# A change to a kernel

A Trainium2 kernel in raw Bass. Each change is traced through the code before it is run; then its result is given, and at the end why.

## The inputs

From the reference program:

~~~python
kernel_name = 'mk_flamingo_gated_d1_seqx_r2_65f1e9'
~~~

The reference program's inputs, by name, type and shape:

~~~text
x: float32 [8, 512, 512]
ctx_1024: float32 [8, 512, 512]
g_xattn: float32 [1]
g_ffn: float32 [1]
L0_xattn_w_igate: float32 [4, 1536]
L0_xattn_b_igate: float32 [4]
L0_xattn_w_fgate: float32 [4, 1536]
L0_xattn_b_fgate: float32 [4]
L0_xattn_ln_weight: float32 [512]
L0_ffn_Wg: float32 [8, 512]
L0_ffn_W1: float32 [8, 512, 2048]
L0_ffn_b1: float32 [8, 2048]
L0_ffn_W2: float32 [8, 2048, 512]
L0_ffn_b2: float32 [8, 512]
~~~

## The kernel

This version passes the check below. Parts that the changes do not touch are left out, as marked.

~~~python
from contextlib import ExitStack
import concourse.bass as bass
from concourse import mybir
F32 = mybir.dt.float32
F32R = mybir.dt.float32r
I32 = mybir.dt.int32
ALU = mybir.AluOpType
ACT = mybir.ActivationFunctionType
AX = mybir.AxisListType
P = 128
B, S, D = 8, 512, 512
NH = 4
DH = D // NH
ST = S // P
KT = D // P
E = 8
HID = 2048
HT = HID // P
TOK = B * S
# ... lines 20 to 23 left out
RT = 2 * -(-CAP // (2 * HI))
CT = 3
NC = HI // CT
CW = CT * RT
assert HI == CT * NC and CW <= 512 and CAP <= HI * RT
PAD = P
NQ = TOPK * TT
LN_EPS = 1e-5
# ... lines 32 to 38 stand in the diff
ROUND = 1.5 * 2 ** 23
START = 3
class Chain:
    def __init__(self, engine, signal, turn=0, per_turn=0):
        self.engine, self.sem, self.turn, self.per_turn, self.n = engine, signal, turn, per_turn, 0
    def __call__(self, ins):
        self.n += 1
        ins.then_inc(self.sem, 1)
        self.engine.wait_ge(self.sem, self.turn * self.per_turn + self.n)
    def closed(self):
        assert self.n == self.per_turn, (self.sem, self.n)
def build(nc, x, ctx_in, g_xattn, g_ffn, w_ig, b_ig, w_fg, b_fg, ln_w, w_router, w1, b1, w2, b2, out):
# ... lines 51 to 57 stand in the diff
    with stack:
        def sb(name, shape, dt=F32, where=stack):
            return where.enter_context(nc.sbuf_tensor(name, shape, dt))
        def sem(name):
            return stack.enter_context(nc.semaphore(name))
        PS = stack.enter_context(nc.psum_tensor("PS", [P, 8, 512], F32))
        ident = sb("ident", [P, P])
# ... lines 65 to 67 left out
        a_mem = ExitStack()
        ones = sb("ones", [P, S], F32, a_mem)
# ... lines 70 to 79 left out
        base = sb("base", [P, NQ, E], F32, a_mem)
        rb = sb("rb", [P, 8, NQ], F32, a_mem)
        row_f = sb("row_f", [P, E * HI], F32, a_mem)
        b_mem = a_mem.enter_context(ExitStack())
        one_lo = sb("one_lo", [P, 2, QG, P], F32, b_mem)
        one_hi = sb("one_hi", [P, 2, QG, E * HI], F32, b_mem)
# ... lines 86 to 105 stand in the diff
        heads = [sb(f"heads{p}", [P, ST, NH, VW], F32, a_mem) for p in range(2)]
        x_back = sb("x_back", [P, ST, D], F32, a_mem)
        xn = sb("xn", [P, ST, D], F32, a_mem)
        xnT = sb("xnT", [P, KT, S], F32, a_mem)
        x_front = sb("x_front", [P, ST, D], F32, a_mem)
        qn = sb("qn", [P, ST, D], F32, a_mem)
        vs = [sb(f"vs{p}", [P, ST, NH, VW], F32, a_mem) for p in range(2)]
        setup_mem = a_mem.enter_context(ExitStack())
        wload = sb("wload", [GR, 3 * D], F32, setup_mem)
        rload = sb("rload", [E, D], F32, setup_mem)
        bload = sb("bload", [E * HT, P], F32, setup_mem)
        setup_mem.close()
# ... lines 118 to 124 stand in the diff
        h_raw = sb("h_raw", [P, 3, CW])
        h_hi = sb("h_hi", [P, 3, CW], F32R)
        h_lo = sb("h_lo", [P, 3, CW], F32R)
        y_out = sb("y_out", [P, CT, D])
# ... lines 129 to 137 left out
        const_in = sem("const_in")
# ... lines 139 to 142 left out
        v_setup = sem("v_setup")
# ... lines 144 to 147 left out
        seed_made = [sem(f"seed_made{k}") for k in range(3)]
        q_made = sem("q_made")
        front_turned = sem("front_turned")
        front_copied = sem("front_copied")
# ... lines 152 to 166 stand in the diff
        scores_made = sem("scores_made")
        scored = sem("scored")
        head_summed = sem("head_summed")
        head_copied = sem("head_copied")
# ... lines 171 to 210 left out
        weight_copied = sem("weight_copied")
        V, A, G, T = nc.vector, nc.scalar, nc.gpsimd, nc.tensor
        N_CONST = 9
# ... lines 214 to 220 stand in the diff
        SCORE_ORDER = [0, 1, 3, 2]
        MADE = [1, 3, 3, 4]
        READ = [-3, -1, -1, 0]
        NEEDED = [1, 2, 4, 4]
        score_ps = [PS[:, SCORE, 0:S], PS[:, SCORE + 1, 0:S - P], PS[:, SCORE + 2, 0:S - 2 * P],
                    PS[:, SCORE + 1, S - P:S]]
        def near(b, step):
            return (b[0], b[1] + step)
        def at(b, each, more):
            return b[0] * (2 * each) + (b[1] * each + more)
        def at_own(b, each, more):
            return b[0] * each + (b[1] // 2 * each + more)
        def number(b):
            return b[0] * 2 + b[1]
        EARLY, MIDDLE = range(0, HT // 2), range(HT // 2, HT - 4)
        LATE = range(HT - 4, HT)
        LAST_BATCH = (0, B - 1)
        def one_hot(out, width, which):
            return nc.vector.tensor_tensor(out, iota_p[:, 0:width].rearrange("p (o c) -> p o c", o=1).to_broadcast([P, QG, width]),
                                           which.rearrange("p (q o) -> p q o", o=1).to_broadcast([P, QG, width]), ALU.is_equal)
        def times_value(ops, g, a):
            value = rb[:, 6 + a, g * QG:(g + 1) * QG].rearrange("p (q o) -> p q o", o=1).to_broadcast([P, QG, E * HI])
            return ops.tensor_tensor(hi_vals[:, g % 2, :, a, :], one_hi[:, g % 2, :, :], value, ALU.mult)
        def there(b):
            return not isinstance(b[0], int) or 0 <= b[1] < B
        YB, HB, XB = 0, 3, 6
# ... lines 247 to 256 left out
        def wait_past(eng, signal, value):
            if not isinstance(value, int) or value > 0:
                eng.wait_ge(signal, value)
        def wait_apart(eng, signal, value):
            if isinstance(value, int):
                return wait_past(eng, signal, value)
            eng.wait_ge(signal, value)
            eng.sem_inc(passed, 1)
# ... lines 265 to 272 left out
        def raw_w1(j):
            return raw[:, (j // 2) % 2, 0:2 * D].rearrange("p (k c) -> p k c", k=KT)[:, :, (j % 2) * P:(j % 2 + 1) * P]
# ... lines 275 to 278 left out
        def _(sp):
            def load_front(b):
                wait_apart(sp, q_made, at(b, 4, 0))
                sp.dma_start(x_front[:, :, :], x_rows[number(b)]).then_inc(x_front_in, 16)
            def load_ctx(b):
                p = b[1] % 2
                wait_apart(sp, head_summed, at(b, 4, -4))
                for t in range(ST):
                    sp.dma_start(vs[p][:, t, :, 0:DH], ctx_rows[number(b), t]).then_inc(ctx_in_sb[p], 16)
# ... lines 288 to 301 stand in the diff
            def store_xn(b):
                wait_apart(sp, xn_made, at(b, 1, 1))
                sp.dma_start(xn_rows[number(b)], xn[:, :, :]).then_inc(xn_stored, 16)
            def slot(b):
                ahead, front, back = near(b, 2), near(b, 1), near(b, -1)
                if there(front):
                    load_ctx(front)
                if there(ahead):
                    load_front(ahead)
                if there(back):
# ... lines 312 to 326 stand in the diff
            sp.dma_start(tanh_f[:, :], g_ffn.partition_broadcast(P)).then_inc(const_in, 16)
            sp.dma_start(gvec[:, :], ln_w.partition_broadcast(P)).then_inc(const_in, 16)
            sp.dma_start(xn_dram[TOK:TOK + PAD, :], zeros[:, :]).then_inc(xn_stored, 16)
            sp.dma_start(out[TOK:TOK + PAD, :], zeros[:, :]).then_inc(x1_stored, 16)
            for b in range(-1, 2):
                slot((0, b))
            with sp.Fori(0, (B - 4) // 2) as i:
                slot((i, 2))
                slot((i, 3))
            for b in range(B - 2, B):
                slot((0, b))
            def load_weights(e, g, wait):
                if wait is not None:
                    wait_apart(sp, w_ready, wait)
                sp.dma_start(raw[:, g % 2, 0:2 * D].rearrange("p (k c) -> p k c", k=KT),
                             w1[e].rearrange("(k p) n -> p k n", p=P)[:, :, 2 * g * P:(2 * g + 2) * P]).then_inc(raw_in[g % 2], 16)
                sp.dma_start(raw[:, g % 2, 2 * D:4 * D].rearrange("p (j n) -> p j n", j=2),
# ... lines 344 to 350 left out
            def load_b2(e):
                wait_apart(sp, y_taken, START + e * HI)
                sp.dma_start(b2_row[:, :], b2[e].partition_broadcast(P)).then_inc(b2_in, 16)
            with sp.Fori(0, E - 1) as e:
# ... lines 355 to 358 left out
            sp.wait_ge(y_added, 16 * HI * E)
            sp.wait_ge(x1_stored, 16 * (B + 1))
            sp.wait_ge(xn_stored, 16 * (B + 1))
            sp.wait_ge(const_in, 16 * N_CONST)
        @block.gpsimd
# ... lines 364 to 370 stand in the diff
            G.affine_select(out=ident[:, :], in_=ones[:, 0:P], compare_op=ALU.is_equal, fill=0.0, base=0,
                            pattern=[[-1, P]], channel_multiplier=1).then_inc(pool_const, 1)
            for p in range(2):
# ... lines 374 to 380 stand in the diff
                   allow_small_or_imprecise_dtypes=True)
            G.iota(token[:, :].rearrange("p (k t) -> p k t", k=TOPK), pattern=[[0, TOPK], [P, TT]], base=-TOK,
                   channel_multiplier=1, allow_small_or_imprecise_dtypes=True)
            G.iota(pad_row[:, :], pattern=[[0, 1]], base=TOK, channel_multiplier=1,
                   allow_small_or_imprecise_dtypes=True).then_inc(pool_const, 1)
            def mask(b, h):
                wait_apart(pool, decay_made, at(b, 4, h + 1))
                diag = decay[h % 2][:, :, :].rearrange("p t s -> p (t s)")
                diag = bass.AP(diag.tensor, diag.offset, [list(diag.ap[0]), [S + P, ST], [1, P]])
                G.affine_select(out=diag, in_=diag, compare_op=ALU.is_ge, fill=0.0, base=0,
                                pattern=[[0, ST], [1, P]], channel_multiplier=-1).then_inc(decay_masked, 1)
            def slot(b):
                if there(b):
                    for h in range(NH):
# ... lines 395 to 397 left out
            with pool.Fori(0, (B - 4) // 2) as i:
                slot((i, 2))
                slot((i, 3))
            for b in range(B - 2, B):
                slot((0, b))
            def first_rests(tiles):
                for j in tiles:
                    pool.wait_ge(w_upper, j + 1)
                    G.tensor_tensor(w_lo[:, w_at(j), 0:D].rearrange("p (k c) -> p k c", k=KT), raw_w1(j),
                                    w_hi[:, w_at(j), 0:D].bitcast(F32).rearrange("p (k c) -> p k c", k=KT), ALU.subtract)
                    G.tensor_tensor(w_lo[:, w_at(j), D:2 * D], raw_w2(j), w_hi[:, w_at(j), D:2 * D].bitcast(F32), ALU.subtract)\
# ... lines 409 to 411 left out
            for g in range(NQ // QG):
                pool.wait_ge(one_hi_made, g + 1)
                times_value(G, g, 0).then_inc(rows_spread, 1)
            pool.wait_ge(table_made, 2)
            pool.wait_ge(xn_stored, 16 * (B + 1))
            pool.wait_ge(x1_stored, 16 * (B + 1))
            pool.wait_ge(const_in, 16 * N_CONST)
            def gather(rows, ring, free):
                if free is not None:
                    wait_apart(pool, rows_turned, free)
                G.indirect_dma_start(out=gathered[0:RT, ring, :], out_offset=None, in_=xn_dram[:, :],
                                     in_offset=bass.IndirectOffsetOnAxis(ap=rows[0:RT, :], axis=0)
                                     ).then_inc(row_in[ring], 16)
            def add_rows(e, u, ordered=True):
# ... lines 426 to 428 left out
                G.indirect_dma_start(out=out[:, :], out_offset=bass.IndirectOffsetOnAxis(ap=rows_add[u % CT][0:RT, :], axis=0),
                                     in_=y_out[0:RT, u % CT, :], in_offset=None, compute_op=ALU.add,
# ... lines 431 to 434 left out
            def expert(e, last):
# ... lines 436 to 438 left out
                G.tensor_copy(rows_turn[:, 0:turns], slot_row[:, bass.ds(e * HI + CT, turns)]).then_inc(turn_rows_copied, 1)
# ... lines 440 to 447 left out
                pool.sem_inc(rows_free, 1)
# ... lines 449 to 452 left out
        def _(pe):
            pe.wait_ge(const_in, 16 * N_CONST)
            pe.wait_ge(pool_const, 4)
            for k in range(3 * KT):
                T.transpose(PS[:, 0, k * GR:(k + 1) * GR], wload[:, k * P:(k + 1) * P], ident[0:GR, 0:GR])
            for k in range(KT):
                T.transpose(PS[:, 1, k * E:(k + 1) * E], rload[:, k * P:(k + 1) * P], ident[0:E, 0:E])
            T.transpose(PS[:, 2, 0:P], bload[:, :], ident[:, :]).then_inc(weights_turned, 1)
            pe.wait_ge(consts_ready, 1)
            def turn_front(b, pos):
# ... lines 463 to 465 left out
                elif t == 0:
                    pe.wait_ge(ctx_in_sb[p], at_own(b, 64, 64))
# ... lines 468 to 470 left out
                for k in range(KT):
                    rows = qn[:, t, k * P:(k + 1) * P] if pos < ST else vs[p][:, t, k, 0:DH]
                    ins = T.transpose(PS[:, TURN + pos % 2, k * P:(k + 1) * P], rows, ident[:, :])
                ins.then_inc(front_turned, 1)
# ... lines 475 to 493 stand in the diff
                    wait_past(pe, scored, at(b, 16, 4 * h + READ[place]))
                    T.matmul(score_ps[t], kT[p][:, h, t * P:(t + 1) * P], qT[p][:, h, t * P:S],
                             start=True, stop=True).then_inc(scores_made, 1)
            def outputs(b, h):
                p = b[1] % 2
                wait_past(pe, head_copied, at(b, 4, h))
                for s in range(ST):
                    pe.wait_ge(scored, at(b, 16, 4 * h + NEEDED[s]))
                    for t in range(s + 1):
                        ins = T.matmul(head_ps[:, s, 0:DH + 1], decay[h % 2][:, t, s * P:(s + 1) * P],
                                       vs[p][:, t, h, 0:DH + 1], start=(t == 0), stop=(t == s))
                ins.then_inc(head_summed, 1)
            def columns_before(b, more):
                return min(b[1] + more, B) if isinstance(b[0], int) else at(b, 1, more)
# ... lines 508 to 514 stand in the diff
                    ins = T.transpose(back_ps(t, spread)[:, k * P:(k + 1) * P], xn[:, t, k * P:(k + 1) * P], ident[:, :])
                ins.then_inc(back_turned, 1)
            def router_products(b):
                pe.wait_ge(back_copied, START + at(b, 4, 4))
                pe.wait_ge(front_copied, min(b[1] + 4, B) * 8 if isinstance(b[0], int) else at(b, 8, 32))
                pe.wait_ge(logits_copied, START + at(b, 1, 0))
                for k in range(KT):
                    ins = T.matmul(PS[0:E, TURN + 1, :], wrouter[:, k, :], xnT[:, k, :], start=(k == 0), stop=(k == KT - 1))
                ins.then_inc(router_summed, 1)
            def turn_logits(b):
                wait_apart(pe, router_copied, at(b, 1, 1))
                for t in range(ST):
                    ins = T.transpose(logit_ps[:, t, :], logit_rows[:, t * P:(t + 1) * P], ident[0:E, 0:E])
                ins.then_inc(logits_made, 1)
            def slot(b):
                front, last = near(b, 1), near(b, -2)
                def turns(kind, *positions):
                    for t in positions:
                        if kind == "q" and there(front):
                            turn_front(front, t)
                        if kind == "ctx" and there(front):
                            turn_front(front, ST + t)
                        if kind == "x1" and there(last):
# ... lines 538 to 550 left out
                if there(b):
                    outputs(b, 0)
                turns("ctx", 0, 1, 2, 3)
                if there(front):
# ... lines 555 to 561 stand in the diff
                    scores(b, 3)
                    outputs(b, 2)
# ... lines 564 to 570 stand in the diff
                    scores(front, 0)
            for b in range(-2, 2):
                slot((0, b))
            with pe.Fori(0, (B - 4) // 2) as i:
                slot((i, 2))
                slot((i, 3))
            for b in range(B - 2, B + 2):
# ... lines 578 to 580 left out
            T.matmul(PS[:, 0, :], upper[:, :], flat, start=True, stop=True)
            T.matmul(PS[:, 1, :], ones[:, 0:P], flat, start=True, stop=True).then_inc(ranks_made, 1)
            for q in range(NQ):
# ... lines 584 to 586 left out
                T.matmul(PS[:, 2, 0:2 * E * HI], one_lo[:, q // QG % 2, q % QG, :], hi_vals[:, q // QG % 2, q % QG, :, :].rearrange("p a h -> p (a h)"),
                         start=(q == 0), stop=(q == NQ - 1)).then_inc(onehot_used, 1)
            def turn_rows(t, bank, landed, copied):
# ... lines 590 to 592 left out
                for k in range(KT):
                    ins = T.transpose(PS[:, XB + bank, k * P:k * P + RT], gathered[0:RT, t, k * P:(k + 1) * P], ident[0:RT, 0:RT])
                ins.then_inc(rows_turned, 1)
# ... lines 596 to 598 left out
            def first_layer(e, n):
# ... lines 600 to 606 left out
                for k in range(KT):
                    for a, (w, v) in enumerate(((w_hi, x_hi), (w_hi, x_lo), (w_lo, x_hi))):
                        ins = T.matmul(PS[:, HB + n % 3, 0:CW], w[:, w_at(j), k * P:(k + 1) * P], v[:, c, k, :],
                                       start=(k == 0 and a == 0), stop=(k == KT - 1 and a == 2))
                ins.then_inc(h_summed, 1)
            def expert(e, last):
                def second_layer(n):
                    c, j = divmod(n, HT)
                    pe.wait_ge(h_split, e * STEPS + (n + 1))
                    for t in range(CT):
                        if j == 0:
                            pe.wait_ge(y_taken, START + e * HI + (CT * (c - 1) + t + 1))
                        for a, (h, w) in enumerate(((h_hi, w_hi), (h_hi, w_lo), (h_lo, w_hi))):
                            ins = T.matmul(PS[0:RT, YB + t, :], h[:, n % 3, t * RT:(t + 1) * RT], w[:, w_at(j), D:2 * D],
                                           start=(j == 0 and a == 0), stop=(j == HT - 1 and a == 2))
                        if j == HT - 1:
                            ins.then_inc(y_tile, 1)
                    if j < HT - 1:
                        ins.then_inc(y_step, 1)
# ... lines 626 to 637 left out
        def _(act):
            def seed(kind, b, chain):
                n = (ST, ST * NH, ST)[kind]
                act.wait_ge(var_made[kind], at(b, 1, 1))
                chain(A.activation(small[kind][:, 3, 0:n], small[kind][:, 2, 0:n], ACT.Ln))
                A.activation(small[kind][:, 3, 0:n], small[kind][:, 3, 0:n], ACT.Exp, scale=-0.5).then_inc(seed_made[kind], 1)
            def copy_front(b, pos):
                dst = (qT, kT)[pos // ST][b[1] % 2][:, :, (pos % ST) * P:(pos % ST + 1) * P]
                act.wait_ge(front_turned, at(b, 8, pos + 1))
                if pos == 0:
                    wait_past(act, head_summed, at(b, 4, -4))
                A.copy(dst, PS[:, TURN + pos % 2, :].rearrange("p (k c) -> p k c", k=KT)).then_inc(front_copied, 1)
            def softplus(b, chain):
# ... lines 651 to 669 stand in the diff
                A.copy(heads[b[1] % 2][:, :, h, 0:DH + 1], head_ps[:, :, 0:DH + 1]).then_inc(head_copied, 1)
            def copy_back(b, t, spread):
                act.wait_ge(back_turned, START + at(b, 4, t + 1))
                if t == 0:
                    act.wait_ge(logits_made, START + at(b, 1, 0))
                A.copy(xnT[:, :, t * P:(t + 1) * P], back_ps(t, spread).rearrange("p (k c) -> p k c", k=KT)).then_inc(back_copied, 1)
            def copy_router(b):
                act.wait_ge(router_summed, at(b, 1, 1))
                act.wait_ge(logits_made, START + at(b, 1, 0))
                A.copy(logit_rows[:, :], PS[0:E, TURN + 1, :]).then_inc(router_copied, 1)
            def slot(b, chain):
                ahead, front, back, last = near(b, 2), near(b, 1), near(b, -1), near(b, -2)
                def copies(kind, *positions):
                    for t in positions:
                        if kind == "q" and there(front):
                            copy_front(front, t)
                        if kind == "ctx" and there(front):
                            copy_front(front, ST + t)
                        if kind == "x1" and there(last):
# ... lines 689 to 697 left out
                    exponentials(b, 1)
                copies("x1", 2, 3)
                if there(b):
                    copy_head(b, 0)
# ... lines 702 to 708 stand in the diff
                    softplus(front, chain)
                if there(b):
                    copy_head(b, 1)
# ... lines 712 to 719 left out
                if there(front):
                    exponentials(front, 0)
            fixed = Chain(act, a_setup)
            A.preload_act_table_set("natural_log_exp_and_others")
            slot((0, -2), fixed)
            act.wait_ge(const_in, 16 * N_CONST)
            A.activation(tanh_x[:, :], tanh_x[:, :], ACT.Tanh)
            A.activation(tanh_f[:, :], tanh_f[:, :], ACT.Tanh).then_inc(tanh_made, 1)
            A.preload_act_table_set("natural_log_exp_and_others")
            for b in range(-1, 2):
                slot((0, b), fixed)
            with act.Fori(0, (B - 4) // 2) as i:
# ... lines 732 to 735 left out
            for b in range(B - 2, B):
                slot((0, b), fixed)
            def upper_x(c, t, bank, turned):
                act.wait_ge(rows_turned, turned)
                A.copy(x_hi[:, c, :, t * RT:(t + 1) * RT],
                       PS[:, XB + bank, :].rearrange("p (k c) -> p k c", k=KT)[:, :, 0:RT]).then_inc(x_upper, 1)
            def upper_w(j, raw_arrived, free=None):
# ... lines 743 to 747 left out
                A.copy(w_hi[:, w_at(j), 0:D].rearrange("p (k c) -> p k c", k=KT), raw_w1(j))
                A.copy(w_hi[:, w_at(j), D:2 * D], raw_w2(j)).then_inc(w_upper, 1)
# ... lines 750 to 752 left out
            act.wait_ge(head_summed, NH * B)
# ... lines 754 to 764 left out
            A.activation(prob[:, :, :], prob[:, :, :], ACT.Exp).then_inc(b_exp, 1)
            first_w(EARLY[6:])
            act.wait_ge(x1_stored, 16 * (B + 1))
            act.wait_ge(xn_stored, 16 * (B + 1))
            act.wait_ge(logits_copied, START + B)
# ... lines 770 to 774 left out
            def hidden(e, n):
                if n % STEPS == 0:
                    if n > 0:
                        act.wait_ge(h_upper, e * STEPS + n)
                    A.copy(b1_now[:, :], b1_all[:, bass.ds(e * HT + n // STEPS * HT, HT)]).then_inc(b1_copied, 1)
# ... lines 780 to 783 left out
                A.activation(h_raw[:, n % 3, :], PS[:, HB + n % 3, 0:CW], ACT.Gelu, bias=b1_now[:, n % HT:n % HT + 1])
                A.activation(h_hi[:, n % 3, :], PS[:, HB + n % 3, 0:CW], ACT.Gelu,
                             bias=b1_now[:, n % HT:n % HT + 1]).then_inc(h_upper, 1)
# ... lines 787 to 799 left out
            with act.Fori(0, E - 1) as e:
                expert(e, False)
            expert(E - 1, True)
# ... lines 803 to 809 stand in the diff
                chain(V.tensor_tensor(w, y, v, ALU.mult))
                chain(V.tensor_tensor(w, w, y, ALU.mult))
                chain(V.tensor_scalar(w, w, -0.5, 1.5, ALU.mult, ALU.add))
                chain(V.tensor_tensor(y, y, w, ALU.mult))
            def row_stats(kind, src, chain):
                for t in range(ST):
                    ins = V.bn_stats(stats[kind][:, t, :], src[:, t, :])
                chain(ins)
                dve.sem_inc(passed, 1)
                mv = small[kind][:, 0:2, 0:ST].rearrange("p a t -> p t a")
                for t in range(ST):
                    ins = V.bn_aggr(mv[:, t, :], stats[kind][:, t, :])
                chain(ins)
                V.tensor_scalar(small[kind][:, 2, 0:ST], small[kind][:, 1, 0:ST], LN_EPS, None, ALU.add).then_inc(var_made[kind], 1)
            def normalise(kind, t, dst, src):
                return V.tensor_scalar(dst[:, t, :], src[:, t, :], small[kind][:, 0, t:t + 1], small[kind][:, 3, t:t + 1],
                                       ALU.subtract, ALU.mult)
# ... lines 827 to 829 left out
            def front_norm(b, chain):
                newton(0, b, ST, chain)
                wait_past(dve, front_turned, at(b, 8, -4))
                for t in range(ST):
# ... lines 834 to 861 stand in the diff
                    dve.wait_ge(scores_made, at(b, 16, 4 * h + MADE[place]))
                    d = decay[h % 2][:, t, t * P:S]
                    V.scalar_tensor_tensor(d, score_ps[t], SCORE_SCALE, d, ALU.mult, ALU.mult).then_inc(scored, 1)
            NHT = ST * NH
            def head_plane(k):
                return small[1][:, k, :]
            def back_stats(b, chain):
                hs, st = heads[b[1] % 2], stats[1]
                dve.wait_ge(head_copied, at(b, 4, 4))
                for t in range(ST):
                    for h in range(NH):
                        ins = V.bn_stats(st[:, t * NH + h, :], hs[:, t, h, 0:DH])
                chain(ins)
                dve.wait_ge(expneg_made, at(b, 1, 1))
                sums = hs[:, :, :, DH]
                r = head_plane(5).rearrange("p (t h) -> p t h", t=ST)
                V.scalar_tensor_tensor(r, sums, -1.0, sums, ALU.mult, ALU.max)
                V.tensor_tensor(head_plane(6), st[:, :, 1], st[:, :, 4], ALU.add)
                V.tensor_tensor(head_plane(7), st[:, :, 1], st[:, :, 4], ALU.subtract)
                chain(V.tensor_tensor(head_plane(8), st[:, :, 2], st[:, :, 5], ALU.add))
                V.tensor_tensor(r, r, expneg[b[1] % 2][:, :, :], ALU.max)
                V.tensor_scalar(head_plane(6), head_plane(6), 0.5, None, ALU.mult)
                chain(V.scalar_tensor_tensor(head_plane(7), head_plane(7), 0.25, head_plane(7), ALU.mult, ALU.mult))
                V.tensor_scalar(head_plane(5), head_plane(5), NORM_EPS, None, ALU.add)
                chain(V.scalar_tensor_tensor(head_plane(7), head_plane(8), 1.0 / DH, head_plane(7), ALU.mult, ALU.add))
                chain(V.reciprocal(head_plane(5), head_plane(5)))
                chain(V.tensor_tensor(head_plane(7), head_plane(7), head_plane(5), ALU.mult))
                chain(V.tensor_tensor(head_plane(7), head_plane(7), head_plane(5), ALU.mult))
                V.tensor_scalar(head_plane(2), head_plane(7), LN_EPS, None, ALU.add).then_inc(var_made[1], 1)
            def back_norm(b, chain):
                hs = heads[b[1] % 2]
                newton(1, b, NHT, chain)
                chain(V.tensor_tensor(head_plane(9), head_plane(3), head_plane(5), ALU.mult))
                for t in range(ST):
                    for h in range(NH):
                        k = t * NH + h
                        ins = V.scalar_tensor_tensor(hs[:, t, h, 0:DH], hs[:, t, h, 0:DH], small[1][:, 6, k:k + 1],
                                                     gvec[:, h * DH:(h + 1) * DH], ALU.subtract, ALU.mult)
                chain(ins)
            def residual(b):
                hs = heads[b[1] % 2]
                dve.wait_ge(x_back_in, at(b, 16, 16))
                for t in range(ST):
                    for h in range(NH):
                        k = t * NH + h
                        mine = x_back[:, t, h * DH:(h + 1) * DH]
                        ins = V.scalar_tensor_tensor(mine, hs[:, t, h, 0:DH], small[1][:, 9, k:k + 1], mine, ALU.mult, ALU.add)
                ins.then_inc(x1_made, 1)
# ... lines 910 to 912 left out
            def second_norm(b, chain):
# ... lines 914 to 916 left out
                for t in range(ST):
                    ins = normalise(2, t, xn, x_back)
                ins.then_inc(xn_made, 1)
# ... lines 920 to 923 left out
            def slot(b, chain):
                ahead, front, back, last = near(b, 2), near(b, 1), near(b, -1), near(b, -2)
# ... lines 926 to 931 left out
                if there(b):
                    weigh(b, 1)
                if there(back):
# ... lines 935 to 953 stand in the diff
                    copy_logits(last)
            slot((0, -2), link)
            dve.wait_ge(weights_turned, 1)
            wt = PS[:, 0, 0:3 * KT * GR].rearrange("p (k g) -> p k g", g=GR)
            link(V.tensor_copy(wgate[:, :, :], wt[:, 0:2 * KT, :]))
            link(V.tensor_tensor(wgate[:, KT:2 * KT, :], wgate[:, KT:2 * KT, :], wt[:, 2 * KT:3 * KT, :], ALU.add))
            link(V.tensor_copy(wrouter[:, :, :], PS[:, 1, 0:KT * E].rearrange("p (k e) -> p k e", e=E)))
            link(V.tensor_copy(b1_all[:, :], PS[:, 2, 0:P]))
            dve.wait_ge(tanh_made, 1)
            link(V.tensor_scalar(gvec[:, :], gvec[:, :], 1.0, tanh_x[:, 0:1], ALU.add, ALU.mult))
            dve.sem_inc(consts_ready, 1)
# ... lines 965 to 967 left out
            with dve.Fori(0, (B - 4) // 2) as i:
                chain = Chain(dve, v_chain, i, 2 * V_SLOT)
# ... lines 970 to 972 left out
            for b in range(B - 2, B):
# ... lines 974 to 983 left out
            dve.wait_ge(logits_copied, START + B)
            def over_e(v, n):
                return v.rearrange("p (q o) -> p q o", o=1).to_broadcast([P, n, E])
            link(V.tensor_reduce(rb[:, 1, 0:TT], logits[:, :, :], AX.X, ALU.max))
            V.tensor_tensor(prob[:, :, :], logits[:, :, :], over_e(rb[:, 1, 0:TT], TT), ALU.subtract).then_inc(b_sub, 1)
            dve.wait_ge(b_exp, 1)
            link(V.tensor_reduce(rb[:, 1, 0:TT], prob[:, :, :], AX.X, ALU.add))
            link(V.reciprocal(rb[:, 1, 0:TT], rb[:, 1, 0:TT]))
            link(V.tensor_tensor(prob[:, :, :], prob[:, :, :], over_e(rb[:, 1, 0:TT], TT), ALU.mult))
            for k in range(TOPK):
# ... lines 994 to 997 left out
                link(V.tensor_tensor(work[:, q0:q1, :], work[:, q0:q1, :], first, ALU.mult))
                link(V.tensor_reduce(rb[:, 2, q0:q1], work[:, q0:q1, :], AX.X, ALU.max))
                link(V.tensor_tensor(chosen[:, q0:q1, :], first, over_e(rb[:, 2, q0:q1], TT), ALU.is_equal))
                if k == 0:
                    link(V.scalar_tensor_tensor(prob[:, :, :], chosen[:, q0:q1, :], -2.0, prob[:, :, :], ALU.mult, ALU.add))
            dve.sem_inc(choice_made, 1)
            dve.wait_ge(ranks_made, 1)
            link(V.tensor_copy(work[:, :, :], PS[:, 1, :].rearrange("p (q e) -> p q e", e=E)))
            for ex in range(E):
                ins = V.tensor_tensor_scan(base[:, :, ex], ones[:, 0:NQ], work[:, :, ex], 0.0, ALU.mult, ALU.add)
            link(ins)
            link(V.tensor_tensor(base[:, :, :], base[:, :, :], work[:, :, :], ALU.subtract))
            link(V.tensor_tensor(base[:, :, :], base[:, :, :], PS[:, 0, :].rearrange("p (q e) -> p q e", e=E), ALU.add))
            link(V.tensor_tensor(base[:, :, :], base[:, :, :], chosen[:, :, :], ALU.mult))
            link(V.tensor_reduce(rb[:, 3, :], base[:, :, :], AX.X, ALU.add))
# ... lines 1013 to 1032 left out
            V.tensor_copy(slot_weight[:, :], PS[:, 2, E * HI:2 * E * HI]).then_inc(table_made, 1)
# ... lines 1034 to 1040 left out
            def rest_of_x(c, t, bank, count):
                dve.wait_ge(x_upper, count)
                V.tensor_tensor(x_lo[:, c, :, t * RT:(t + 1) * RT], PS[:, XB + bank, :].rearrange("p (k c) -> p k c", k=KT)[:, :, 0:RT],
                                x_hi[:, c, :, t * RT:(t + 1) * RT].bitcast(F32), ALU.subtract).then_inc(x_ready, 1)
            dve.wait_ge(x1_stored, 16 * (B + 1))
            dve.wait_ge(xn_stored, 16 * (B + 1))
# ... lines 1047 to 1052 left out
            def expert(e, last):
# ... lines 1054 to 1056 left out
                def take(c):
                    for t in range(CT):
# ... lines 1059 to 1066 left out
                        V.tensor_tensor(y_out[0:RT, t, :], PS[0:RT, YB + t, :], b2_row[0:RT, :], ALU.add).then_inc(y_taken, 1)
                def weigh_rows(c):
                    for t in range(CT):
# ... lines 1070 to 1072 left out
                        V.tensor_scalar(y_out[0:RT, t, :], y_out[0:RT, t, :], weight_now[0:RT, u:u + 1], None,
                                        ALU.mult).then_inc(y_ready, 1)
# ... lines 1075 to 1113 left out
~~~

## The check

Each version is built for the chip and then run in the instruction-level simulator with its race detector on. The run must end, and the outputs must be finite and agree with the reference within bounds. A version can fail by a data race, a semaphore race, a deadlock, NaN or inf, wrong values, a read of memory that it has not written, or a refusal by the build. The simulator fills memory that was never written with NaN and refuses most reads of bytes that still belong to an earlier tile. The race detector takes semaphore waits and drains, with what follows from them, as order. Queue order serves between TensorE's matmuls and transposes, except in the row-tile case below; on another engine it does not order a compute instruction's write after an earlier compute instruction's read, whatever the distance. It also counts as data races, when nothing orders them, two engines on one PSUM bank and 32-partition quadrant, reads included; two matmuls from different row tiles of one tiling mode into one bank and quadrant; and two Pool instructions in which different Q7 cores both read or both write the same 16 partitions, the cores being counted from each operand's start partition. A wait on an engine's compute instruction covers its earlier compute instructions. Most reads of SBUF or PSUM bytes last written under another tensor's name are refused, padding included.

## Change 1, to the kernel above

~~~diff
--- before.py
+++ after.py
@@ -32,7 +32,7 @@
 NORM_EPS = 1e-6
 SCORE_SCALE = float(DH) ** -0.5
 VW = DH + 2
-GR = 36
+GR = 2 * NH
 DROPPED = 1000.0
 LOWEST = -3.0e38
 QG = 8
@@ -51,7 +51,7 @@
     x_rows = x.rearrange("b (t p) d -> b p t d", p=P)
     ctx_rows = ctx_in.rearrange("b (t p) (h c) -> b t p h c", p=P, h=NH)
     xn_dram = nc.dram_tensor("xn_rows", (TOK + PAD, D), F32, kind="Internal").ap()
-    negmax_dram = nc.dram_tensor("negmax_rows", (B, NH * S), F32, kind="Internal").ap()
+    maxima_dram = nc.dram_tensor("maxima_rows", (B, NH * S), F32, kind="Internal").ap()
     out_rows = out[0:TOK, :].rearrange("(b t p) d -> b p t d", b=B, p=P)
     xn_rows = xn_dram[0:TOK, :].rearrange("(b t p) d -> b p t d", b=B, p=P)
     stack = ExitStack()
@@ -86,20 +86,20 @@
         hi_vals = sb("hi_vals", [P, 2, QG, 2, E * HI], F32, b_mem)
         b_mem.close()
         zeros = sb("zeros", [P, D], F32, a_mem)
-        gate_bias = sb("gate_bias", [GR, 1], F32, a_mem)
+        gate_bias = sb("gate_bias", [P, GR], F32, a_mem)
+        not_after = sb("not_after", [P, P], F32, a_mem)
         tanh_x = sb("tanh_x", [P, 1], F32, a_mem)
         wrouter = sb("wrouter", [P, KT, E], F32, a_mem)
         wgate = sb("wgate", [P, 2 * KT, GR], F32, a_mem)
         gvec = sb("gvec", [P, D], F32, a_mem)
-        g_f = sb("g_f", [NH, S], F32, a_mem)
-        g_i = sb("g_i", [NH, S], F32, a_mem)
-        g_t = sb("g_t", [NH, S], F32, a_mem)
-        g_cum = sb("g_cum", [NH, S], F32, a_mem)
+        g_pre = sb("g_pre", [P, ST, GR], F32, a_mem)
+        g_t = sb("g_t", [P, ST, NH], F32, a_mem)
+        g_log = sb("g_log", [P, ST, NH], F32, a_mem)
+        g_cum = sb("g_cum", [P, ST, NH], F32, a_mem)
         g_max = sb("g_max", [NH, S], F32, a_mem)
-        g_rows = sb("g_rows", [GR, S], F32, a_mem)
-        g_neg = sb("g_neg", [NH, S], F32, a_mem)
         logit_rows = sb("logit_rows", [E, S], F32, a_mem)
-        cols = [sb(f"cols{p}", [P, ST, GR], F32, a_mem) for p in range(2)]
+        cols = [sb(f"cols{p}", [P, ST, NH], F32, a_mem) for p in range(2)]
+        top_log = [sb(f"top_log{p}", [P, ST, NH], F32, a_mem) for p in range(2)]
         expneg = [sb(f"expneg{p}", [P, ST, NH], F32, a_mem) for p in range(2)]
         stats = [sb(f"stats{k}", [P, (ST, ST * NH, ST)[k], 6], F32, a_mem) for k in range(3)]
         small = [sb(f"small{k}", [P, 10, ST * NH], F32, a_mem) for k in range(3)]
@@ -118,7 +118,7 @@
         qT = [sb(f"qT{p}", [P, KT, S], F32, a_mem) for p in range(2)]
         kT = [sb(f"kT{p}", [P, KT, S], F32, a_mem) for p in range(2)]
         decay = [sb(f"decay{p}", [P, ST, S], F32, a_mem) for p in range(2)]
-        negmax = [sb(f"negmax{p}", [P, NH, S], F32, a_mem) for p in range(2)]
+        maxima = [sb(f"maxima{p}", [P, NH, S], F32, a_mem) for p in range(2)]
         a_mem.close()
         x_hi = sb("x_hi", [P, NC, KT, CW], F32R)
         x_lo = sb("x_lo", [P, NC, KT, CW], F32R)
@@ -152,15 +152,17 @@
         back_turned = sem("back_turned")
         back_copied = sem("back_copied")
         gates_made = sem("gates_made")
-        gates_taken = sem("gates_taken")
         abs_made = sem("abs_made")
         softplus_made = sem("softplus_made")
-        negrow_made = sem("negrow_made")
-        negrow_out = sem("negrow_out")
-        negmax_in = [sem(f"negmax_in{p}") for p in range(2)]
-        gate_rows_made = sem("gate_rows_made")
+        logs_made = sem("logs_made")
+        sums_made = sem("sums_made")
+        rows_made = sem("rows_made")
+        max_made = sem("max_made")
+        max_out = sem("max_out")
+        max_turned = sem("max_turned")
+        top_made = sem("top_made")
+        maxima_in = [sem(f"maxima_in{p}") for p in range(2)]
         cols_made = sem("cols_made")
-        cols_copied = sem("cols_copied")
         expneg_made = sem("expneg_made")
         decay_made = sem("decay_made")
         decay_masked = sem("decay_masked")
@@ -214,7 +216,9 @@
         TURN, GATE, SCORE, HEAD = 0, 2, 3, 6
         places = PS[:, HEAD:HEAD + 2, :].rearrange("p b (s c) -> p (b s) c", s=2)
         head_ps = places[:, :, 0:VW]
-        cols_ps = PS[:, GATE, 0:ST * GR].rearrange("p (t g) -> p t g", t=ST)
+        gates_ps = PS[:, GATE, 0:ST * GR].rearrange("p (t g) -> p t g", t=ST)
+        sums_ps = PS[:, GATE, 32:32 + ST * NH].rearrange("p (t h) -> p t h", t=ST)
+        max_ps = PS[:, GATE, 64:64 + ST * NH].rearrange("p (t h) -> p t h", t=ST)
         logit_ps = PS[:, TURN + 1, 0:ST * E].rearrange("p (t e) -> p t e", t=ST)
         def back_ps(t, spread):
             return PS[:, (GATE, SCORE, SCORE + 1, SCORE + 2)[t] if spread else GATE, :]
@@ -288,14 +292,14 @@
             def load_back(b):
                 wait_apart(sp, x1_stored, at(b, 16, 16))
                 sp.dma_start(x_back[:, :, :], x_rows[number(b)]).then_inc(x_back_in, 16)
-            def spread_negmax(b):
+            def spread_maxima(b):
                 p = b[1] % 2
-                wait_apart(sp, negrow_made, at(b, 1, 1))
-                sp.dma_start(negmax_dram[number(b)].rearrange("(h s) -> h s", h=NH), g_neg[:, :]).then_inc(negrow_out, 16)
-                wait_apart(sp, negrow_out, at(b, 16, 16))
+                wait_apart(sp, max_made, at(b, 1, 1))
+                sp.dma_start(maxima_dram[number(b)].rearrange("(h s) -> h s", h=NH), g_max[:, :]).then_inc(max_out, 16)
+                wait_apart(sp, max_out, at(b, 16, 16))
                 wait_apart(sp, decay_made, at(b, 4, -4))
-                sp.dma_start(negmax[p][:, :, :].rearrange("q h s -> q (h s)"),
-                             negmax_dram[number(b)].partition_broadcast(P)).then_inc(negmax_in[p], 16)
+                sp.dma_start(maxima[p][:, :, :].rearrange("q h s -> q (h s)"),
+                             maxima_dram[number(b)].partition_broadcast(P)).then_inc(maxima_in[p], 16)
             def store_x1(b):
                 wait_apart(sp, x1_made, START + at(b, 1, 1))
                 sp.dma_start(out_rows[number(b)], x_back[:, :, :]).then_inc(x1_stored, 16)
@@ -312,15 +316,15 @@
                     load_back(back)
                     store_x1(back)
                 if there(front):
-                    spread_negmax(front)
+                    spread_maxima(front)
                 if there(back):
                     store_xn(back)
             slot((0, -2))
             sp.wait_ge(pool_const, 1)
             sp.dma_start(wload[0:NH, :], w_fg).then_inc(const_in, 16)
-            sp.dma_start(wload[32:32 + NH, :], w_ig).then_inc(const_in, 16)
-            sp.dma_start(gate_bias[0:NH, :], b_fg.rearrange("(h o) -> h o", o=1)).then_inc(const_in, 16)
-            sp.dma_start(gate_bias[32:32 + NH, :], b_ig.rearrange("(h o) -> h o", o=1)).then_inc(const_in, 16)
+            sp.dma_start(wload[NH:GR, :], w_ig).then_inc(const_in, 16)
+            sp.dma_start(gate_bias[:, 0:NH], b_fg.partition_broadcast(P)).then_inc(const_in, 16)
+            sp.dma_start(gate_bias[:, NH:GR], b_ig.partition_broadcast(P)).then_inc(const_in, 16)
             sp.dma_start(rload[:, :], w_router).then_inc(const_in, 16)
             sp.dma_start(bload[:, :], b1.rearrange("e (j p) -> (e j) p", p=P)).then_inc(const_in, 16)
             sp.dma_start(tanh_x[:, :], g_xattn.partition_broadcast(P)).then_inc(const_in, 16)
@@ -364,7 +368,6 @@
         def _(pool):
             for s in from_start:
                 pool.sem_inc(s, START)
-            G.memset(wload[:, :], 0.0)
             G.memset(zeros[:, :], 0.0).then_inc(pool_const, 1)
             G.memset(ones[:, :], 1.0).then_inc(pool_const, 1)
             pool.wait_ge(pool_const, 2)
@@ -374,7 +377,8 @@
                 G.memset(vs[p][:, :, :, DH:VW], 1.0)
             G.affine_select(out=upper[:, :], in_=ones[:, 0:P], compare_op=ALU.is_gt, fill=0.0, base=0,
                             pattern=[[1, P]], channel_multiplier=-1)
-            G.memset(g_rows[:, :], 0.0)
+            G.affine_select(out=not_after[:, :], in_=ones[:, 0:P], compare_op=ALU.is_ge, fill=0.0, base=0,
+                            pattern=[[1, P]], channel_multiplier=-1)
             G.iota(iota_e[:, :, :], pattern=[[0, NQ], [-1, E]], base=E, channel_multiplier=0,
                    allow_small_or_imprecise_dtypes=True)
             G.iota(iota_p[:, :], pattern=[[1, P]], base=0, channel_multiplier=0,
@@ -475,19 +479,31 @@
             def gate_products(b):
                 p = b[1] % 2
                 pe.wait_ge(front_copied, at(b, 8, 8))
-                wait_past(pe, gates_taken, at(b, 1, 0))
+                wait_past(pe, top_made, at(b, 1, 0))
                 if b[1] >= 2:
                     pe.wait_ge(back_copied, START + at(b, 4, -8))
-                for k in range(2 * KT):
-                    src = qT[p][:, k, :] if k < KT else kT[p][:, k - KT, :]
-                    ins = T.matmul(PS[0:GR, GATE, :], wgate[:, k, :], src, start=(k == 0), stop=(k == 2 * KT - 1))
+                for t in range(ST):
+                    for k in range(2 * KT):
+                        src = (qT[p] if k < KT else kT[p])[:, k % KT, t * P:(t + 1) * P]
+                        ins = T.matmul(gates_ps[:, t, :], src, wgate[:, k, :], start=(k == 0), stop=(k == 2 * KT - 1))
                 ins.then_inc(gates_made, 1)
-            def gate_columns(b):
-                wait_apart(pe, gate_rows_made, at(b, 1, 1))
-                wait_apart(pe, cols_copied, at(b, 1, 0))
-                for t in range(ST):
-                    ins = T.transpose(cols_ps[:, t, :], g_rows[:, t * P:(t + 1) * P], ident[0:GR, 0:GR])
-                ins.then_inc(cols_made, 1)
+            def gate_sums(b):
+                pe.wait_ge(logs_made, at(b, 1, 1))
+                T.matmul(sums_ps, not_after[:, :], g_log[:, :, :], start=True, stop=False)
+                for t in range(ST - 1):
+                    earlier = g_log[:, t:t + 1, :].to_broadcast([P, ST - 1 - t, NH])
+                    ins = T.matmul(sums_ps[:, t + 1:ST, :], ones[:, 0:P], earlier, start=False, stop=(t == ST - 2))
+                ins.then_inc(sums_made, 1)
+            def turn_gates(b):
+                pe.wait_ge(cols_made, at(b, 1, 1))
+                for t in range(ST):
+                    ins = T.transpose(PS[0:NH, GATE, t * P:(t + 1) * P], cols[b[1] % 2][:, t, :], ident[:, :])
+                ins.then_inc(rows_made, 1)
+            def turn_maxima(b):
+                wait_apart(pe, max_made, at(b, 1, 1))
+                for t in range(ST):
+                    ins = T.transpose(max_ps[:, t, :], g_max[:, t * P:(t + 1) * P], ident[0:NH, 0:NH])
+                ins.then_inc(max_turned, 1)
             def scores(b, h):
                 p = b[1] % 2
                 for place, t in enumerate(SCORE_ORDER):
@@ -508,7 +524,7 @@
             def turn_back(b, t, spread):
                 pe.wait_ge(xn_made, at(b, 1, 1))
                 if t == 0:
-                    pe.wait_ge(cols_copied, columns_before(b, 3))
+                    pe.wait_ge(top_made, columns_before(b, 3))
                 if t == 0 or not spread:
                     pe.wait_ge(back_copied, START + at(b, 4, t))
                 for k in range(KT):
@@ -555,7 +571,12 @@
                     gate_products(front)
                 if there(b):
                     scores(b, 2)
+                if there(front):
+                    gate_sums(front)
+                if there(b):
                     outputs(b, 1)
+                if there(front):
+                    turn_gates(front)
                 if there(last) and there(b):
                     router_products(last)
                 if there(b):
@@ -564,7 +585,7 @@
                 if there(last) and there(b):
                     turn_logits(last)
                 if there(front):
-                    gate_columns(front)
+                    turn_maxima(front)
                 if there(b):
                     outputs(b, 3)
                 if there(front):
@@ -651,19 +672,19 @@
                 act.wait_ge(abs_made, at(b, 1, 1))
                 chain(A.activation(g_t[:, :], g_t[:, :], ACT.Exp, scale=-1.0))
                 A.activation(g_t[:, :], g_t[:, :], ACT.Ln, bias=1.0).then_inc(softplus_made, 1)
-            def exp_negmax(b):
-                act.wait_ge(cols_copied, at(b, 1, 1))
+            def exp_top(b):
+                act.wait_ge(top_made, at(b, 1, 1))
                 wait_past(act, x1_made, START + at(b, 1, -1))
-                A.activation(expneg[b[1] % 2][:, :, :], cols[b[1] % 2][:, :, 32:32 + NH], ACT.Exp).then_inc(expneg_made, 1)
+                A.activation(expneg[b[1] % 2][:, :, :], top_log[b[1] % 2][:, :, :], ACT.Exp, scale=-1.0).then_inc(expneg_made, 1)
             def exponentials(b, h):
                 p = b[1] % 2
                 if h == 0:
-                    act.wait_ge(cols_copied, at(b, 1, 1))
-                    act.wait_ge(negmax_in[p], at_own(b, 16, 16))
+                    act.wait_ge(cols_made, at(b, 1, 1))
+                    act.wait_ge(maxima_in[p], at_own(b, 16, 16))
                 wait_past(act, head_summed, at(b, 4, h - 1))
                 for t in range(ST):
-                    ins = A.activation(decay[h % 2][:, t, t * P:S], negmax[p][:, h, t * P:S], ACT.Exp,
-                                       bias=cols[p][:, t, h:h + 1])
+                    ins = A.activation(decay[h % 2][:, t, t * P:S], maxima[p][:, h, t * P:S], ACT.Exp,
+                                       bias=cols[p][:, t, h:h + 1], scale=-1.0)
                 ins.then_inc(decay_made, 1)
             def copy_head(b, h):
                 act.wait_ge(head_summed, at(b, 4, h + 1))
@@ -702,7 +723,7 @@
                 copies("ctx", 0, 1, 2, 3)
                 if there(b):
                     exponentials(b, 2)
-                    exp_negmax(b)
+                    exp_top(b)
                 if there(ahead):
                     seed(0, ahead, chain)
                 if there(front):
@@ -803,7 +824,7 @@
         @block.vector
         def _(dve):
             link = Chain(dve, v_setup)
-            V_SLOT = 30
+            V_SLOT = 27
             def newton(kind, b, n, chain):
                 v, y, w = (small[kind][:, k, 0:n] for k in (2, 3, 4))
                 dve.wait_ge(seed_made[kind], at(b, 1, 1))
@@ -834,28 +855,27 @@
                     normalise(0, t, qn, x_front).then_inc(q_made, 1)
             def gates_first(b, chain):
                 dve.wait_ge(gates_made, at(b, 1, 1))
-                gates = PS[:, GATE, :]
-                V.tensor_scalar(g_f[:, :], gates[0:NH, :], gate_bias[0:NH, 0:1], None, ALU.add)
-                chain(V.tensor_scalar(g_i[:, :], gates[32:32 + NH, :], gate_bias[32:32 + NH, 0:1], None, ALU.add))
-                dve.sem_inc(gates_taken, 1)
-                V.scalar_tensor_tensor(g_t[:, :], g_f[:, :], -1.0, g_f[:, :], ALU.mult, ALU.max).then_inc(abs_made, 1)
-            def gates_second(b, chain):
+                bias = gate_bias[:, :].rearrange("p (o g) -> p o g", o=1).to_broadcast([P, ST, GR])
+                chain(V.tensor_tensor(g_pre[:, :, :], gates_ps, bias, ALU.add))
+                f = g_pre[:, :, 0:NH]
+                V.scalar_tensor_tensor(g_t[:, :, :], f, -1.0, f, ALU.mult, ALU.max).then_inc(abs_made, 1)
+            def gate_logs(b):
                 dve.wait_ge(softplus_made, at(b, 1, 1))
-                chain(V.scalar_tensor_tensor(g_f[:, :], g_f[:, :], 0.0, g_t[:, :], ALU.min, ALU.subtract))
-                chain(V.tensor_tensor_scan(g_cum[:, :], ones[0:NH, :], g_f[:, :], 0.0, ALU.mult, ALU.add))
-                chain(V.tensor_tensor(g_i[:, :], g_i[:, :], g_cum[:, :], ALU.subtract))
-                chain(V.tensor_tensor_scan(g_max[:, :], ones[0:NH, :], g_i[:, :], LOWEST, ALU.mult, ALU.max))
-                wait_past(dve, negrow_out, at(b, 16, 0))
-                wait_past(dve, cols_made, at(b, 1, 0))
-                V.tensor_scalar(g_neg[:, :], g_max[:, :], -1.0, None, ALU.mult).then_inc(negrow_made, 1)
-                V.tensor_copy(g_rows[0:NH, :], g_i[:, :])
-                V.scalar_tensor_tensor(g_rows[32:32 + NH, :], g_cum[:, :], -1.0, g_max[:, :], ALU.mult, ALU.subtract)\
-                    .then_inc(gate_rows_made, 1)
-            def gate_columns(b):
-                dve.wait_ge(cols_made, at(b, 1, 1))
+                V.scalar_tensor_tensor(g_log[:, :, :], g_pre[:, :, 0:NH], 0.0, g_t[:, :, :], ALU.min, ALU.subtract)\
+                    .then_inc(logs_made, 1)
+            def gate_columns(b, chain):
+                dve.wait_ge(sums_made, at(b, 1, 1))
                 wait_past(dve, decay_made, at(b, 4, -4))
+                V.tensor_tensor(cols[b[1] % 2][:, :, :], g_pre[:, :, NH:GR], sums_ps, ALU.subtract).then_inc(cols_made, 1)
+                chain(V.tensor_copy(g_cum[:, :, :], sums_ps))
+            def gate_maxima(b):
+                dve.wait_ge(rows_made, at(b, 1, 1))
+                wait_past(dve, max_out, at(b, 16, 0))
+                V.tensor_tensor_scan(g_max[:, :], ones[0:NH, :], PS[0:NH, GATE, :], LOWEST, ALU.mult, ALU.max).then_inc(max_made, 1)
+            def gate_tops(b):
+                dve.wait_ge(max_turned, at(b, 1, 1))
                 wait_past(dve, expneg_made, at(b, 1, -1))
-                V.tensor_copy(cols[b[1] % 2][:, :, :], cols_ps).then_inc(cols_copied, 1)
+                V.tensor_tensor(top_log[b[1] % 2][:, :, :], g_cum[:, :, :], max_ps, ALU.add).then_inc(top_made, 1)
             def weigh(b, h):
                 dve.wait_ge(decay_masked, at(b, 4, h + 1))
                 for place, t in enumerate(SCORE_ORDER):
@@ -935,19 +955,24 @@
                     residual(back)
                 if there(ahead):
                     front_stats(ahead, chain)
+                if there(front):
+                    gates_first(front, chain)
+                if there(ahead):
                     front_norm(ahead, chain)
                 if there(front):
-                    gates_first(front, chain)
+                    gate_logs(front)
                 if there(b):
                     weigh(b, 2)
                 if there(front):
-                    gates_second(front, chain)
+                    gate_columns(front, chain)
                 if there(back):
                     second_stats(back, chain)
+                if there(front):
+                    gate_maxima(front)
                 if there(b):
                     weigh(b, 3)
                 if there(front):
-                    gate_columns(front)
+                    gate_tops(front)
                 if there(back):
                     second_norm(back, chain)
                 if there(last):
~~~

### Trace

1. The diff, hunk by hunk.
 - GR goes from 36 to 8. negmax_dram is renamed maxima_dram.
 - gate_bias becomes [P, 8]. not_after, g_pre, g_log and top_log are added; g_t, g_cum and cols are reshaped to [P, ST, NH]. g_f, g_i, g_rows and g_neg go. negmax becomes maxima.
 - Semaphores gates_taken, negrow_*, negmax_in, gate_rows_made and cols_copied go. logs_made, sums_made, rows_made, max_made, max_out, max_turned, top_made and maxima_in arrive.
 - Bank GATE (2) gets gates_ps in columns 0:32, sums_ps in 32:48, max_ps in 64:80.
 - SP: spread_maxima stores g_max; the constant loads change shape.
 - Pool: the wload and g_rows memsets go, and affine_select writes not_after.
 - PE: gate_products, gate_sums, turn_gates, turn_maxima; turn_back waits on top_made.
 - ACT: exp_top, and exponentials with scale -1.
 - DVE: V_SLOT 30 to 27, five gate functions, new slot order.

2. Constants. wload rows 0:4 and 4:8 are now both loaded, and PE transposes exactly GR = 8 rows, so the removed memset leaves nothing unread. Four changed DMAs replace four, so N_CONST = 9 holds. Neither removed memset incremented pool_const. not_after precedes the last iota, whose pool_const increment PE awaits at 4. The setup bank use is 3\*4\*8 = 96 columns, matching `wt`.

3. Chain count. The old gates_first had 1 chained call and gates_second had 4, five in all. The new gates_first has 1 and gate_columns has 1. 30 - 5 + 2 = 27, equal to V_SLOT.

4. Values of the sums. not_after[p, m] is kept where m - p >= 0, so the first matmul gives an inclusive sum inside each tile. Then t = 0 adds to tiles 1..3, t = 1 to 2..3, t = 2 to 3. The first has start=True over 32:48 and sets all of those bits; the rest accumulate. The clear covers the whole bank's bits, as the Trainium skill's PSUM page states, but gates_ps groups are finished and only data remains there. In gate_products each t group completes before the next start, so cleared bits do no harm. The decay exponent is cols - maxima, with cols = i - cum, as before. top_log = cum + max, and its exp with scale -1 equals the old value.

5. Operand rules. gates_first reads one PSUM tensor and one SBUF broadcast. gate_columns, gate_tops and gate_maxima each take one PSUM input. turn_gates transposes [P, 4] into [4, P] with the full identity; four outputs fill 512 columns, one bank. turn_maxima uses ident[0:4, 0:4]. All are legal.

6. Does the order deadlock? Slot -1, front 0: DVE runs front_stats(1), gates_first(0), front_norm(1), gate_logs(0). ACT runs seed(0, ahead=1), then softplus(0), which needs abs_made from gates_first. No cycle. Middle slot b = 2: PE issues scores(2, 2) before blocking on logs_made for batch 3, and DVE weigh(2, 2) needs only those scores and decay from exponentials(2, 2), masked by Pool. turn_gates(3) needs gate_columns(3), after weigh(2, 2), whose scores are already issued. scores(2, 3) needs weigh(2, 2), done before. gate_maxima needs turn_gates, issued before scores(2, 3). gate_tops follows turn_maxima, which needs gate_maxima. For the last batches, front is absent and these calls vanish together. No cycle in the printed lines.

7. Bank GATE from products to sums: PE writes gates_ps, DVE reads it in the chained tensor_tensor, and gate_sums waits on logs_made, later on DVE. Ordered.

8. Bank GATE from sums to rows. DVE issues
 `V.tensor_tensor(cols..., sums_ps, ALU.subtract).then_inc(cols_made, 1)` and then
 `chain(V.tensor_copy(g_cum[:, :, :], sums_ps))`.
 PE issues `pe.wait_ge(cols_made, at(b, 1, 1))` and then transposes into `PS[0:NH, GATE, t * P:(t + 1) * P]`.
 Does anything make PE wait for the tensor_copy? For front 0, cols_made reaches 1 when the subtraction completes. The copy comes after it, and a wait on an instruction covers only earlier ones. The copy's own increment goes to the DVE chain semaphore, on which the DVE itself waits. PE's next wait on a later DVE gate result is max_made in turn_maxima, after turn_gates.

9. Do the addresses meet? The t = 0 transpose writes partitions 0:4, columns 0:128 of bank 2. The copy reads partitions 0:128, columns 32:48 of bank 2. Partitions 0:4, columns 32:48 are both read by DVE and overwritten by PE. Even disjoint columns would count, since the skill's PSUM page makes any two engines on one bank and quadrant a collision. In slot -1 `there(b)` is false, so outputs(b, 1) adds no wait either; in slot b its scored waits concern weigh(b, 1), earlier on DVE than gate_columns. The pair is unordered for every batch.

10. Remaining places. From rows to maxima: the scan reads the GATE rows and increments max_made, and turn_maxima waits for it. g_max is rewritten only after max_out, and after max_turned awaited in gate_tops. g_log is rewritten after DVE passed sums_made. cols[p] is reused after rows_made and the decay_made wait. top_log[p] waits on expneg_made. The next gate_products waits on top_made, which follows all DVE reads of the bank. Each of these is closed by its named wait.

11. Weighing: values, counts, operands and progress hold. The one fault is the g_cum copy placed after the increment that releases turn_gates. It is present already at batch 0, before any output could be compared, and the detector goes by order, not by timing. The expected result is a report of a data race in bank GATE between the DVE read of sums_ps and the PE transpose.

Verdict before the run: it fails with a data race (chance of passing: 3 in 100).

### Result

The version failed with a data race.

~~~text
PsumBankConflict: PSUM bank conflict (core 0): PE WRITE(PS) and the earlier DVE READ(PS) both use PSUM bank 2, partitions 0-31, and nothing orders them: the earlier instruction is DVE instruction #44 and engine PE is only synchronized with DVE instructions through #43.
Prior Instruction I-6367 : DVE TensorCopy out=[dt.float32@g_cum_set:[[16, 128], [1, 16]]] in=[dt.float32@PS_set+1056:[[4096, 128], [1, 16]]]  update:S[v_setup]++1
Current Instruction I-972 :  PE Matmult wait:S[cols_made]>=1 out=[dt.float32@PS_set+1024:[[4096, 4], [1, 128]]] in=[dt.float32@ident_set:[[128, 128], [1, 128]], dt.float32@cols0_set:[[16, 128], [1, 4]]] start_tensor_calc=True stop_tensor_calc=True is_transpose=True tile_size=(128, 32) tile_position=(0, 0) 
~~~

## Trying a fix

Steps 8 and 9 found this: DVE instruction #44 is the `g_cum` TensorCopy from `sums_ps`, while `cols_made>=1` gives PE order only through #43. Its transpose uses the same bank 2, partitions 0-31. The copy must precede the instruction that increments `cols_made`.

~~~diff
--- before.py
+++ after.py
@@ -867,6 +867,6 @@
                 dve.wait_ge(sums_made, at(b, 1, 1))
                 wait_past(dve, decay_made, at(b, 4, -4))
+                chain(V.tensor_copy(g_cum[:, :, :], sums_ps))
                 V.tensor_tensor(cols[b[1] % 2][:, :, :], g_pre[:, :, NH:GR], sums_ps, ALU.subtract).then_inc(cols_made, 1)
-                chain(V.tensor_copy(g_cum[:, :, :], sums_ps))
             def gate_maxima(b):
                 dve.wait_ge(rows_made, at(b, 1, 1))
~~~

Both reads of `sums_ps` now precede the `cols_made` increment, so `turn_gates` starts after both. The chained calls stay at 27. The subtraction loses its following chain wait, but `rows_made`, awaited in `gate_maxima`, orders it before `g_pre` is rewritten. No new cycle arises, because the copy needs only `sums_made`. The remaining risk is a second fault in the later gate stages or in buffers reused after the batches, which the early stop left untested. Chance of passing: 86 in 100.

The patched version passed the check.

The run confirms that both reads of `sums_ps` now precede the release of `turn_gates`; the patched version was not run on a chip. The patch cures the fault and keeps the whole change. The DVE now waits for the chained `g_cum` copy before the subtraction, an order that no data needs, since the two write different tensors. The try's "must precede" is too strict: the old order of the reads would also serve if `cols_made` were raised by a `dve.sem_inc` after the chained copy, as `gates_taken` was before the change. The printed code shows no other place to mend.

## Why change 1 failed

The deciding rule is in the check's text: a wait on an engine's compute instruction covers it and the engine's earlier compute instructions, so an increment on the first of two reads says nothing of the second. Before the change, `gates_taken` was raised only after the chained second read of the gate bank, and `cols_copied` sat on the single read of `cols_ps`.

A chip would be exposed too: the Trainium skill's PSUM page says a TensorE write and a VectorE access on one bank and quadrant at once raise `PSUM_COLLISION`, and the reader mostly gets wrong data. The t = 0 transpose also overwrites columns 32 to 47, which the copy reads. Whether the two overlap in time on a chip was not run.

The trace in hindsight. Steps 8 and 9 decided it, and both hold: one on order, the other on bank and quadrant.

Recounted: 8 gate rows, 96 setup columns, 5 old chained calls against 2 new ones giving 27, columns 32:48 in bank 2. One count in step 2 is false: three changed DMAs replace three, not four, because the load of `wload[0:NH, :]` from `w_fg` is unchanged. Its conclusion that `N_CONST = 9` holds is still right.

Step 3's `V_SLOT` total assumes the unchanged chained calls, some of them in left-out lines, add up as before; the patched version keeps both new chained calls and passes with 27. Step 6 relied on partly printed slot bodies; the patched version, whose change to the order of work is only inside `gate_columns`, shows no deadlock in the simulator. Steps 4 and 10 are likewise supported in the simulator by that pass.

To carry over. When an engine's compute instructions make several accesses to memory that another engine overwrites next, check that what the writer waits for covers the last of those accesses: an increment on that access or on a later compute instruction of the same engine, or one raised after a wait for it or a drain. In PSUM the check is by bank and quadrant, not by address.
